# Router logits path: bias folded into the ScalarE copy, PE transpose instead of the fold matmul, VectorE reduction of the hi and lo halves, and renumbered ranking semaphore

A Trainium2 kernel in raw Bass, reviewed for correctness before it was run.

## The reference

~~~python
import numpy as np
import jax
import jax.numpy as jnp
def _softmax(x, axis=-1):
    return jax.nn.softmax(x, axis=axis)
def _gelu(x):
    return jax.nn.gelu(x, approximate=True)
def _silu(x):
    return jax.nn.silu(x)
def _sigmoid(x):
    return jax.nn.sigmoid(x)
def _layernorm(x, axis=-1, eps=1e-05):
    m = jnp.mean(x, axis=axis, keepdims=True)
    v = jnp.var(x, axis=axis, keepdims=True)
    return (x - m) / jnp.sqrt(v + eps)
def _scatter_add(tgt, idx, src, axis=0):
    return tgt.at[idx].add(src)
def _segment_sum(src, seg, n):
    return jax.ops.segment_sum(src, seg, n)
kernel_name = 'mk_seq_preln_d1_jaxref_r4_ac9fea'
def setup_inputs(seed: int=0):
    np.random.seed(seed)
    _w = jnp.asarray
    def _L0_attn_setup():
        import jax, jax.numpy as jnp
        import numpy as np
        MODEL_DIM = 256
        NUM_HEADS = 16
        HEAD_DIM = MODEL_DIM // NUM_HEADS
        WINDOW_SIZE = 64
        BATCH = 1
        SEQ_LEN = 1024
        def local_causal_bias(seq_len, window_size, dtype):
            i = jnp.arange(seq_len)[:, None]
            j = jnp.arange(seq_len)[None, :]
            allowed = (j <= i) & (j > i - window_size)
            neg_inf = jnp.array(-jnp.inf, dtype=dtype)
            return jnp.where(allowed, jnp.array(0.0, dtype=dtype), neg_inf)
        key = jax.random.key(seed)
        k_h, k_q, k_k, k_v, k_o = jax.random.split(key, 5)
        s = 1.0 / np.sqrt(MODEL_DIM)
        hidden = jax.random.normal(k_h, (BATCH, SEQ_LEN, MODEL_DIM), dtype=jnp.float32)
        Wq = jax.random.normal(k_q, (MODEL_DIM, MODEL_DIM), dtype=jnp.float32) * s
        Wk = jax.random.normal(k_k, (MODEL_DIM, MODEL_DIM), dtype=jnp.float32) * s
        Wv = jax.random.normal(k_v, (MODEL_DIM, MODEL_DIM), dtype=jnp.float32) * s
        Wo = jax.random.normal(k_o, (MODEL_DIM, MODEL_DIM), dtype=jnp.float32) * s
        return {'hidden': hidden, 'Wq': Wq, 'Wk': Wk, 'Wv': Wv, 'Wo': Wo}
    _L0_attn_in = _L0_attn_setup()
    def _L0_ffn_setup():
        import jax, jax.numpy as jnp
        import numpy as np
        H = 256
        I = 128
        E = 8
        K = 2
        SI = I * 2
        B, S = (2, 256)
        def _mlp(x, gw, uw, dw):
            return jax.nn.silu(x @ gw.T) * (x @ uw.T) @ dw.T
        key = jax.random.key(seed)
        ks = jax.random.split(key, 9)
        s = 0.02
        return {'x': jax.random.normal(ks[0], (B, S, H), jnp.float32), 'gate_w': jax.random.normal(ks[1], (E, H), jnp.float32) * s, 'lb_bias': jnp.zeros((E,), jnp.float32), 'expert_gate_w': jax.random.normal(ks[2], (E, I, H), jnp.float32) * s, 'expert_up_w': jax.random.normal(ks[3], (E, I, H), jnp.float32) * s, 'expert_down_w': jax.random.normal(ks[4], (E, H, I), jnp.float32) * s, 'shared_gate_w': jax.random.normal(ks[5], (SI, H), jnp.float32) * s, 'shared_up_w': jax.random.normal(ks[6], (SI, H), jnp.float32) * s, 'shared_down_w': jax.random.normal(ks[7], (H, SI), jnp.float32) * s}
    _L0_ffn_in = _L0_ffn_setup()
    _d = {'L0_attn_hidden': _L0_attn_in['hidden'], 'L0_attn_Wq': _L0_attn_in['Wq'], 'L0_attn_Wk': _L0_attn_in['Wk'], 'L0_attn_Wv': _L0_attn_in['Wv'], 'L0_attn_Wo': _L0_attn_in['Wo'], 'L0_ffn_gate_w': _L0_ffn_in['gate_w'], 'L0_ffn_lb_bias': _L0_ffn_in['lb_bias'], 'L0_ffn_expert_gate_w': _L0_ffn_in['expert_gate_w'], 'L0_ffn_expert_up_w': _L0_ffn_in['expert_up_w'], 'L0_ffn_expert_down_w': _L0_ffn_in['expert_down_w'], 'L0_ffn_shared_gate_w': _L0_ffn_in['shared_gate_w'], 'L0_ffn_shared_up_w': _L0_ffn_in['shared_up_w'], 'L0_ffn_shared_down_w': _L0_ffn_in['shared_down_w']}
    _x0 = _d['L0_attn_hidden']
    _d['L0_attn_hidden'] = jax.random.normal(jax.random.fold_in(jax.random.key(seed), 1), (4, 1024, 256), dtype=_x0.dtype)
    del _x0
    return _d
def reference(L0_attn_hidden, L0_attn_Wq, L0_attn_Wk, L0_attn_Wv, L0_attn_Wo, L0_ffn_gate_w, L0_ffn_lb_bias, L0_ffn_expert_gate_w, L0_ffn_expert_up_w, L0_ffn_expert_down_w, L0_ffn_shared_gate_w, L0_ffn_shared_up_w, L0_ffn_shared_down_w):
    def _L0_attn_ref(hidden, Wq, Wk, Wv, Wo):
        import jax, jax.numpy as jnp
        import numpy as np
        MODEL_DIM = 256
        NUM_HEADS = 16
        HEAD_DIM = MODEL_DIM // NUM_HEADS
        WINDOW_SIZE = 64
        BATCH = 1
        SEQ_LEN = 1024
        def local_causal_bias(seq_len, window_size, dtype):
            i = jnp.arange(seq_len)[:, None]
            j = jnp.arange(seq_len)[None, :]
            allowed = (j <= i) & (j > i - window_size)
            neg_inf = jnp.array(-jnp.inf, dtype=dtype)
            return jnp.where(allowed, jnp.array(0.0, dtype=dtype), neg_inf)
        B, S, D = hidden.shape
        def proj(x, W):
            y = jnp.einsum('bsd,ed->bse', x, W)
            return y.reshape(B, S, NUM_HEADS, HEAD_DIM).transpose(0, 2, 1, 3)
        q = proj(hidden, Wq)
        k = proj(hidden, Wk)
        v = proj(hidden, Wv)
        scale = 1.0 / np.sqrt(HEAD_DIM)
        bias = local_causal_bias(S, WINDOW_SIZE, hidden.dtype)
        scores = jnp.einsum('bhqd,bhkd->bhqk', q, k) * scale + bias
        attn = jax.nn.softmax(scores, axis=-1)
        out = jnp.einsum('bhqk,bhkd->bhqd', attn, v)
        out = out.transpose(0, 2, 1, 3).reshape(B, S, D)
        return jnp.einsum('bsd,ed->bse', out, Wo)
    def _L0_ffn_ref(x, gate_w, lb_bias, expert_gate_w, expert_up_w, expert_down_w, shared_gate_w, shared_up_w, shared_down_w):
        import jax, jax.numpy as jnp
        import numpy as np
        H = 256
        I = 128
        E = 8
        K = 2
        SI = I * 2
        B, S = (2, 256)
        def _mlp(x, gw, uw, dw):
            return jax.nn.silu(x @ gw.T) * (x @ uw.T) @ dw.T
        b, s, h = x.shape
        xf = x.reshape(-1, h)
        logits = xf @ gate_w.T + lb_bias
        scores = jax.nn.sigmoid(logits.astype(jnp.float32))
        topw, topi = jax.lax.top_k(scores, K)
        topw = (topw / (topw.sum(-1, keepdims=True) + 1e-08)).astype(x.dtype)
        out = jnp.zeros_like(xf)
        for e in range(E):
            m = topi == e
            sel = m.any(axis=-1)
            cnt = m.sum()
            wmean = (topw * m).sum() / jnp.maximum(cnt, 1).astype(topw.dtype)
            y = _mlp(xf, expert_gate_w[e], expert_up_w[e], expert_down_w[e])
            out = out + jnp.where(sel[:, None], y * wmean, jnp.zeros((), x.dtype))
        out = out.reshape(b, s, h)
        out = out + _mlp(x, shared_gate_w, shared_up_w, shared_down_w)
        return out
    x = L0_attn_hidden
    x = x + _L0_attn_ref(_layernorm(x, axis=-1), L0_attn_Wq, L0_attn_Wk, L0_attn_Wv, L0_attn_Wo)
    x = x + _L0_ffn_ref(_layernorm(x, axis=-1), L0_ffn_gate_w, L0_ffn_lb_bias, L0_ffn_expert_gate_w, L0_ffn_expert_up_w, L0_ffn_expert_down_w, L0_ffn_shared_gate_w, L0_ffn_shared_up_w, L0_ffn_shared_down_w)
    return x
_drawn_inputs = setup_inputs
def setup_inputs(seed=0):
    import zlib
    import numpy as np
    out = dict(_drawn_inputs(seed))
    spreads = {'L0_ffn_lb_bias': (0.0, 0.8)}
    factors = {'L0_ffn_gate_w': 8.0,
     'L0_ffn_expert_gate_w': 6.958,
     'L0_ffn_expert_up_w': 6.864,
     'L0_ffn_expert_down_w': 6.879,
     'L0_ffn_shared_gate_w': 3.461,
     'L0_ffn_shared_up_w': 3.425,
     'L0_ffn_shared_down_w': 3.429}
    for name, (base, spread) in spreads.items():
        noise = np.random.default_rng([zlib.crc32(name.encode()), seed]).standard_normal(out[name].shape)
        drawn = base * np.exp(spread * noise) if base else spread * noise
        out[name] = jnp.asarray(drawn.astype(out[name].dtype))
    for name, factor in factors.items():
        out[name] = (out[name] * factor).astype(out[name].dtype)
    return out
~~~

## The kernel before

This version passed the check below.

Parts that the change does not touch are left out, as marked.

~~~python
from contextlib import ExitStack
import concourse.bass as bass
from concourse import mybir
F32 = mybir.dt.float32
F32R = mybir.dt.float32r
I32 = mybir.dt.int32
BF16 = mybir.dt.bfloat16
ALU = mybir.AluOpType
ACT = mybir.ActivationFunctionType
AX = mybir.AxisListType
P = 128
D = 256
KT = D // P
H, HD = 16, 16
WIN = 64
GT = 256
TPG = GT // P
BPG = GT // WIN
HPT = P // HD
QH = HPT // 2
E = 8
EI = 128
MASKED = -1.0e30
EPS = 1e-5
K = 2
ZR = D + 16
def expert_tiles(T):
    return (K * T + E * (P - 1)) // P
def expert_packs(T):
    return -(-expert_tiles(T) // 8)
def constants(T):
    at, c = {}, 0
    for name, n in (("token", T // P), ("before", P), ("region", E), ("expert", E), ("lower", E * E),
                    ("upto", E * E), ("tile_rows", T // P), ("tile", expert_tiles(T)), ("choice", K), ("quad", HPT // 2), ("index", 1), ("octal", 8 * expert_packs(T)), ("fold", E)):
        at[name] = (c, n)
        c += n
    return at, c
def layer(nc, x, wqkvo, wgate, bias, wffn, identity, consts, out):
    T = x.shape[0]
    NT = T // P
    NG = T // GT
    GPB = 1024 // GT
    XC = 8
    NS = wffn.shape[1] - E
    NTS = expert_tiles(T)
    REGION = T + P
    GA = 5
    NU = 3
    NW = E + NS
    at, NCONST = constants(T)
    with ExitStack() as ctx:
        def sb(name, shape, dt=F32):
            return ctx.enter_context(nc.sbuf_tensor(name, shape, dt))
        def sem(name):
            return ctx.enter_context(nc.semaphore(name))
# ... lines 56 to 106 left out
        slots = sb("slots", [P, TPG, E])
        slot = sb("slot", [P, GPB, K, TPG], I32)
        fill = sb("fill", [P, ZR])
        fill_at = sb("fill_at", [P, E], I32)
        counts = sb("counts", [P, 4, E])
        tile_e, tile_w = sb("tile_e", [P, NTS]), sb("tile_w", [P, NTS])
        NPK = expert_packs(T)
        tile_digits, tile_packs = sb("tile_digits", [P, 8 * NPK]), sb("tile_packs", [P, NPK], I32)
        tile_sums = sb("tile_sums", [P, NPK])
        tile_row = sb("tile_row", [P, NTS + 1], I32)
        dest = sb("dest", [P, 8], I32)
        wD = sb("wD", [P, NS, 2 * P])
        parts = sb("parts", [2 * E, GT])
        wAflat = wA[:, :, :, :, :].rearrange("p a w k c -> p (a w k c)")
        z1 = wAflat[:, 0:2 * 2 * D].rearrange("p (b a c) -> p b a c", b=2, a=2)
        hT = wAflat[:, 2048:2048 + 2 * 2 * P].rearrange("p (b a c) -> p b a c", b=2, a=2)
        ps = ctx.enter_context(nc.psum_tensor("ps", [P, 8, 512], F32))
        S = [ps[:, 2 * i:2 * i + 2, :] for i in range(2)]
        yo = vm[:, :, :, :, :].rearrange("p a t h d -> p (a t h d)").rearrange("p (b c) -> p b c", b=8)
        vtflat = vt[:, :, :, :, :].rearrange("p a t h d -> p (a t h d)")
        hf = vtflat[:, 0:NU * GT].rearrange("p (a c) -> p a c", a=NU)
        sg = vtflat[:, NU * GT:2 * NU * GT].rearrange("p (a c) -> p a c", a=NU)
        h1 = vtflat[:, 1536:1536 + 4 * P].rearrange("p (a b c) -> p a b c", a=2, b=2)
        ya = [flat[:, c:c + K * TPG * D].rearrange("p (t j d) -> p j t d", j=K, t=TPG) for flat, n in (
            (bd[:, :, :, :, :, :].rearrange("p a m n h q -> p (a m n h q)"), 4),
            (z[:, :, :, :].rearrange("p g t c -> p (g t c)"), 2), (wraw, 2))
            for c in range(0, n * K * TPG * D, K * TPG * D)]
        NY = len(ya)
# ... lines 135 to 141 left out
        few = probs[:, 1, 704:704 + E * NT].rearrange("p (e k) -> p e k", e=E)
        def const(name):
            return cst[:, at[name][0]:at[name][0] + at[name][1]]
        s_zt = [sem(f"zT_loaded_{i}") for i in range(5)]
# ... lines 146 to 150 left out
        PV, RT, BANK_A, BANK_B = 4, 5, 6, 7
# ... lines 152 to 155 left out
        LAST = BPG * NG - 1
# ... lines 157 to 189 left out
        s_rc, s_o, s_oTp = sem("reciprocals"), sem("o_ready"), sem("oT_in_psum")
        s_oTh, s_oTl = sem("oT_hi"), sem("oT_lo")
        s_wo, s_x2 = sem("attention_out_in_psum"), sem("x2_ready")
        s_zTp, s_zTh, s_zTl = sem("zT_in_psum"), sem("zT_hi"), sem("zT_lo")
        s_lgp, s_lg = sem("logits_in_psum"), sem("logits_ready")
        s_zst = sem("zT_stored")
        s_tok = sem("tokens_numbered")
        s_pl = sem("places_step")
        s_rk, s_cum, s_sl, s_ix, s_sc = (sem("ranking_step"), sem("places_in_psum"), sem("places_copied"),
                                         sem("slots_ready"), [sem(f"rows_scattered_{i}") for i in range(GPB)])
        s_dg, s_tb, s_dw, s_wb = (sem("table_columns"), sem("table_in_psum"), sem("weight_column"), sem("tile_weights_in_psum"))
        s_lgT, s_lgc = sem("logits_by_experts_in_psum"), sem("logits_by_experts_copied")
        s_wD = sem("shared_down_weights_loaded")
        s_cnt, s_fo, s_fill, s_tab, s_tw = (sem("counts_in_psum"), sem("fill_places"), sem("tiles_filled"),
                                            sem("tile_table"), sem("tile_weights"))
        s_zin, s_ysc = [sem(f"rows_loaded_{i}") for i in range(8)], [sem(f"rows_out_{i}") for i in range(8)]
        s_T, s_zh, s_zl = sem("rows_transposed"), sem("rows_hi"), sem("rows_lo")
        s_g1, s_s1, s_h1 = sem("tile_gate_up"), sem("tile_silu"), sem("tile_hidden")
        s_hT, s_hTh, s_hTl = sem("hidden_transposed"), sem("hiddenT_hi"), sem("hiddenT_lo")
        s_d1, s_y1, s_ds = sem("tile_out"), sem("tile_scaled"), sem("tile_places")
        s_ya = [sem(f"expert_rows_{i}") for i in range(NY)]
        s_yy, s_cb = sem("expert_rows_together"), sem("expert_rows_added")
        s_wG = sem("router_weights_split")
        s_esc = sem("router_scores")
        s_rt, s_cs, s_tot = sem("routing_step"), sem("column_sums"), sem("totals_in_psum")
# ... lines 215 to 218 left out
        z_slots = nc.dram_tensor("z_slots", (E * REGION + P, ZR), F32, kind="Internal").ap()
        y_rows = nc.dram_tensor("y_rows", (K * T, D), F32, kind="Internal").ap()
        zT_dram = nc.dram_tensor("zT_scratch", (NG, P, 2 * KT * GT), F32, kind="Internal").ap()
# ... lines 222 to 231 left out
        def sweep(eng, step, prologue, epilogue):
# ... lines 233 to 235 left out
            epilogue()
        def sweep_tiles(eng, tile, begin=None):
            def eight(q):
                if begin:
# ... lines 240 to 246 left out
        XPC = NT // XC
        with nc.Block() as block:
            @block.sync
            def _(eng):
                xv = x.rearrange("(t p) d -> p t d", p=P)
                eng.dma_start(xs[:, 0:TPG, :], xv[:, 0:TPG, :]).then_inc(s_x0, 16)
                eng.dma_start(wraw[:, 0:1024], wqkvo[:, 0:1024]).then_inc(s_w, 16)
                eng.dma_start(identf[:, :], identity).then_inc(s_id, 16)
                eng.dma_start(xs[:, TPG:XPC, :], xv[:, TPG:XPC, :]).then_inc(s_x[0], 16)
                eng.dma_start(cst[:, :], consts).then_inc(s_const, 16)
                eng.dma_start(wraw[:, 1024:2048], wqkvo[:, 1024:2048]).then_inc(s_w2, 16)
                eng.dma_start(graw[:, :, :], wgate).then_inc(s_const, 16)
                eng.dma_start(biasb[:, :], bias.partition_broadcast(P)).then_inc(s_const, 16)
                def load_x(i):
                    eng.dma_start(xs[:, i * XPC:(i + 1) * XPC, :],
# ... lines 262 to 351 left out
            def _(eng):
# ... lines 353 to 360 left out
                def rstd_of(which, value):
                    eng.wait_ge(s_st[which], TPG * value)
                    if which == 0:
                        after(eng, s_yz[0], TPG * (value - 1))
                        eng.tensor_tensor(minus_mean[:, 0, :], mv[:, 0, :, 0], minus1[:, :], ALU.mult).then_inc(s_mm, 1)
                    eng.tensor_tensor(rstd[:, which, :], mv[:, which, :, 1], epsb[:, :], ALU.add).then_inc(s_ve[which], 1)
                    eng.wait_ge(s_ve[which], value)
                    eng.tensor_tensor(rstd[:, which, :], rstd[:, which, :], mhalf[:, :], ALU.pow).then_inc(s_rs[which], 1)
                    if which == 0:
                        eng.wait_ge(s_rs[0], value)
                        eng.wait_ge(s_mm, value)
                        eng.tensor_tensor(minus_mean[:, 1, :], minus_mean[:, 0, :], rstd[:, 0, :], ALU.mult).then_inc(s_sh, 1)
                chain(eng.memset(neglo[:, :, :], 0.0))
                eng.memset(shift[:, :, :], 0.0).then_inc(s_pad, 1)
# ... lines 375 to 385 left out
                eng.wait_ge(s_id, 16)
                eng.tensor_copy(identb[:, :], identf[:, :]).then_inc(s_masks, 1)
                eng.memset(onesb[:, :], 1.0).then_inc(s_masks, 1)
                chain(eng.memset(onesf[:, :], 1.0))
                rstd_of(0, 2)
                eng.wait_ge(s_const, 48)
                chain(eng.tensor_copy(before[:, :], const("before")))
                chain(eng.memset(fill[:, 0:D], 0.0))
                chain(eng.memset(fill[:, D:D + 1], 1.0 * K * T))
                chain(eng.memset(fill[:, D + 1:D + 2], -1.0))
                chain(eng.memset(fill[:, D + 2:ZR], 0.0))
                chain(eng.memset(z[:, :, :, D + 2:ZR].rearrange("p g t c -> p (g t) c"), 0.0))
                eng.memset(seen[:, :], 0.0).then_inc(s_setup, 1)
                eng.wait_ge(s_setup, 1)
                def places(G, c):
                    eng.wait_ge(s_rk, 8 * (G + 1))
                    eng.tensor_tensor(picked[:, K, :, :], chosen[:, G % 2, 0, :, :],
                                      const("expert").unsqueeze(1).to_broadcast([P, TPG, E]), ALU.mult).then_inc(s_pl, 1)
                    eng.wait_ge(s_sl, G + 1)
                    eng.tensor_tensor(picked[:, 0:K, :, :], slots[:, :, :].unsqueeze(1).to_broadcast([P, K, TPG, E]),
                                      chosen[:, G % 2, :, :, :], ALU.mult).then_inc(s_pl, 1)
                    eng.tensor_tensor(seen[:, :], seen[:, :], sel[:, TPG * G, :], ALU.add).then_inc(s_pl, 1)
                    eng.wait_ge(s_pl, 8 * G + 3)
                    eng.tensor_tensor(seen[:, :], seen[:, :], sel[:, TPG * G + 1, :], ALU.add).then_inc(s_pl, 1)
                    for n, w in ((5, 4), (6, 2), (7, 1)):
                        eng.tensor_tensor(picked[:, :, :, 0:w], picked[:, :, :, 0:w], picked[:, :, :, w:2 * w],
                                          ALU.add).then_inc(s_pl, 1)
                        eng.wait_ge(s_pl, 8 * G + n)
                    eng.tensor_copy(slot[:, c, :, :], picked[:, 0:K, :, 0]).then_inc(s_ix, 1)
# ... lines 415 to 466 left out
            def _(eng):
# ... lines 468 to 524 left out
                def maxima_T(b, n):
                    eng.wait_ge(s_R, b + 1)
                    if n is not None:
                        eng.wait_ge(s_nm, b)
                    eng.transpose(ps[:, RT, 0:P], rmax[:, (n or 0) % 2, :], identf[:, :]).then_inc(s_RT, 1)
                def shift_of(b, g, n):
                    eng.wait_ge(s_mr[n % 2], 32 * (2 * g + n // 2 + 1))
# ... lines 532 to 554 left out
                def oT_of(b):
                    eng.wait_ge(s_o, b + 1)
                    eng.transpose(ps[:, pv_bank(b), 0:P], o[:, :], identf[:, :]).then_inc(s_oTp, 1)
                def wo_of(G, tiles=range(TPG)):
                    if 0 in tiles:
# ... lines 560 to 578 left out
                        after(eng, s_lg, G)
                        transposes(z[:, c], BANK_B, s_zTp)
                def logits_by_experts(G):
                    eng.wait_ge(s_zTl, G + 1)
                    for k in range(KT):
                        for a in range(2):
                            mm = eng.matmul(ps[0:2 * E, BANK_B, 0:GT], wG[:, a, k, :, :].rearrange("p a e -> p (a e)"),
                                            zT[:, a, k, :], start=(k == 0 and a == 0), stop=(k == KT - 1 and a == 1))
                    mm.then_inc(s_lgT, 1)
                def logits_of(G):
                    eng.wait_ge(s_lgc, G + 1)
                    for t in range(TPG):
                        mm = eng.matmul(ps[:, BANK_B, GT + E * t:GT + E * (t + 1)], parts[:, t * P:(t + 1) * P],
                                        const("fold")[0:2 * E, :], start=True, stop=True)
                    mm.then_inc(s_lgp, 1)
                def places_of(G):
                    eng.wait_ge(s_rk, 8 * (G + 1))
                    after(eng, s_ix, G)
                    one = [sel[:, bass.ds(TPG * G + t, 1), :].rearrange("p o e -> p (o e)") for t in range(TPG)]
                    out = [ps[:, RT, 256 + E * t:256 + E * (t + 1)] for t in range(TPG)]
                    eng.matmul(out[0], before[:, :], one[0], start=True, stop=False)
                    eng.matmul(out[0], onesb[:, :], seen[:, :], start=False, stop=True)
                    eng.matmul(out[1], before[:, :], one[1], start=True, stop=False)
                    eng.matmul(out[1], onesb[:, :], one[0], start=False, stop=False)
                    eng.matmul(out[1], onesb[:, :], seen[:, :], start=False, stop=True).then_inc(s_cum, 1)
                def step(g, turn, place, par, old, ahead):
                    for n in range(BPG):
                        b = BPG * g + n
                        n2, par2 = (n + 1) % BPG, par if n < BPG - 1 else 1 - par
# ... lines 608 to 646 left out
                        if n == 1 and not ahead:
                            logits_of(g - 2)
                            eng.wait_ge(s_lg, g - 1)
                        if n in (1, 2) and old:
                            wo_of(g - 1, (n - 1,))
# ... lines 652 to 706 left out
                def epilogue():
# ... lines 708 to 721 left out
                    logits_by_experts(NG - 2)
                    zT_of(NG - 1, GPB - 1)
                    logits_of(NG - 2)
                    down(0)
                    eng.wait_ge(s_x2, TPG * (NG - 1) + 1)
                    gate_up(2)
                    places_of(NG - 2)
                    eng.wait_ge(s_lg, NG - 1)
                    logits_by_experts(NG - 1)
                    down(1)
                    logits_of(NG - 1)
                    gate_up(3)
                    eng.wait_ge(s_rk, 8 * NG)
                    eng.wait_ge(s_ix, NG - 1)
                    for n, column in enumerate((sel[:, NT - 2, :], sel[:, NT - 1, :], seen[:, :])):
                        mm = eng.matmul(ps[:, RT, 288:288 + E], onesb[:, :], column, start=n == 0, stop=n == 2)
                    mm.then_inc(s_cnt, 1)
                    places_of(NG - 1)
                    gate_up(4)
                    eng.wait_ge(s_x2, TPG * NG)
                    down(2)
                    gate_up(5)
                    down(3)
                    eng.wait_ge(s_dg, 1)
                    eng.matmul(ps[:, BANK_B, 64:64 + 2 * NTS], onesf[:, :], probs[:, 0, 64:64 + 2 * NTS],
                               start=True, stop=True).then_inc(s_tb, 1)
                    gate_up(6)
                    down(4)
# ... lines 750 to 753 left out
                    eng.wait_ge(s_cs, 1)
                    eng.matmul(ps[:, BANK_B, 0:E], onesf[:, :], wsum, start=True, stop=True).then_inc(s_tot, 1)
                    gate_up(8)
                    eng.wait_ge(s_dw, 1)
                    eng.matmul(ps[:, BANK_B, 256:256 + NTS], onesf[:, :], diag[2], start=True, stop=True).then_inc(s_wb, 1)
                    down(6)
                    gate_up(9)
# ... lines 761 to 777 left out
                def hidden_T(t, q, m):
# ... lines 779 to 781 left out
                    after(eng, s_hTl, t - 1)
                    eng.transpose(ps[:, 6 + m % 2, 0:P], h1[:, m % 2, 1, :], identf[:, :]).then_inc(s_hT, 1)
                def tile_down(t, q, m):
                    e = expert_of(t)
# ... lines 786 to 789 left out
                    product(ps[:, 2 + m % 2, 0:D], lambda a: hT[:, m % 2, a, :],
                            lambda b: weights(e, b, 4 * P, 6 * P), True, True).then_inc(s_d1, 1)
                def tile(q, m):
                    if 8 * q + m + 2 < NTS:
                        rows_T(*later(q, m, 2))
# ... lines 795 to 821 left out
            def _(eng):
                def flat(ap):
                    return ap.rearrange("p a k c -> p (a k c)")
                def hi_of(dst, src_bank, s_in, s_out, G):
                    eng.wait_ge(s_in, G + 1)
                    eng.copy(dst, ps[:, src_bank, :].rearrange("p (a c) -> p a c", a=2)).then_inc(s_out, 1)
                def v_copy(G, par, parts=(0, 1, 2, 3)):
                    if isinstance(G, int) and G == 0:
                        eng.wait_ge(s_v1, 4)
# ... lines 831 to 834 left out
                    if 1 in parts:
                        eng.copy(vm[64:P, par, :, :, 0:HD], src[0:64])
                        eng.copy(vm[0:64, par, 1, :, 0:HD], src[64:P, 0])
                        eng.copy(vm[0:64, 1 - par, 0, :, 0:HD], src[64:P, 1]).then_inc(s_v, 1)
                def q_copy(G):
                    eng.wait_ge(s_qp, G + 1)
                    eng.copy(qs[:, :], ps[:, BANK_A, :]).then_inc(s_qs, 1)
                    eng.wait_ge(s_qs, G + 1)
                def q_by_heads(G, par, heads, last=QH - 1):
# ... lines 844 to 859 left out
                def pv_copy(b):
                    eng.wait_ge(s_pv, b + 1)
                    dst = pvs_of_last if pv_bank(b) != PV else pvs[:, :]
                    eng.copy(dst, ps[:, pv_bank(b), 0:2 * KT * WIN]).then_inc(s_pvc, 1)
                def oT_hi(b, n):
                    eng.wait_ge(s_oTp, b + 1)
                    eng.copy(oT[:, 0, :, n, :], ps[:, pv_bank(b), 0:P].rearrange("p (c q) -> p c q", c=2)).then_inc(s_oTh, 1)
                def normalise_y(G):
                    eng.wait_ge(s_sh, G + 1)
                    for t in range(TPG):
                        eng.activation(y[:, t, :], xs[:, TPG * G + t, :], ACT.Identity, bias=minus_mean[:, 1, t:t + 1],
                                       scale=rstd[:, 0, t:t + 1]).then_inc(s_yz[0], 1)
                def logits_copy(G):
                    eng.wait_ge(s_lgT, G + 1)
                    after(eng, s_lgp, G)
                    eng.copy(parts[:, :], ps[0:2 * E, BANK_B, 0:GT]).then_inc(s_lgc, 1)
                def zT_hi(G, stored):
                    if stored:
                        eng.wait_ge(s_zst, 16 * G)
                    if isinstance(G, int) and G == NG - 1:
                        eng.wait_ge(s_lgp, NG - 1)
                        hi_of(zT[:, 0, :, :], PV, s_zTp, s_zTh, G)
                    else:
                        hi_of(zT[:, 0, :, :], BANK_B, s_zTp, s_zTh, G)
                def step(g, turn, place, par, old, ahead):
                    for n in range(BPG):
                        if old == 0 and n == 0:
                            eng.wait_ge(s_wAl, 4)
# ... lines 888 to 904 left out
                        if n == 3 and 2 <= g < NW + 2:
                            w = g - 2
                            eng.wait_ge(s_wf[w % 2], 16 * (w // 2 + 1))
                            eng.copy(wF[0][:, weights_at(w), :], wraw_of[:, w % 2, :]).then_inc(s_wFh, 1)
                        if n == 3 and ahead == 2:
                            hi_of(yT[:, 0, :, :], BANK_A, s_yTp, s_yTh, g + 2)
# ... lines 911 to 916 left out
                        if n == 1 and ahead:
                            q_by_heads(g + 1, 1 - par, (3,))
                            eng.wait_ge(s_k, g + 1)
                            eng.copy(kT[:, 1 - par, :, 0, :], kT[:, par, :, BPG, :]).then_inc(s_halo, 1)
                        if n == 2 and ahead:
                            v_copy(g + 1, 1 - par, (1, 2, 3))
# ... lines 923 to 944 left out
                def silu_of(i):
                    eng.wait_ge(s_gu, i + 1)
                    after(eng, s_hf, i - 2)
                    eng.activation(sg[:, i % NU, :], ps[:, unit_banks[i % NU], 0:GT], ACT.Silu).then_inc(s_sg, 1)
                    if i % NS == NS - 1:
                        load_zt(i)
                def epilogue():
                    pv_copy(LAST)
                    eng.wait_ge(s_wo, TPG * (NG - 1))
                    oT_hi(LAST - 1, BPG - 2)
                    oT_hi(LAST, BPG - 1)
                    silu_of(0)
                    zT_hi(NG - 2, True)
                    silu_of(1)
                    logits_copy(NG - 2)
                    zT_hi(NG - 1, True)
                    silu_of(2)
                    logits_copy(NG - 1)
                    for i in range(3, 5):
                        silu_of(i)
                    eng.wait_ge(s_rk, 8 * NG)
                    eng.activation(esc, logits[:, :, :], ACT.Sigmoid).then_inc(s_esc, 1)
                    for i in range(5, NS * GA):
                        silu_of(i)
                sweep(eng, step, prologue, epilogue)
                def rows_hi(t, q, m):
                    eng.wait_ge(s_T, t + 1)
                    after(eng, s_g1, t - 1)
                    eng.copy(z1[:, m % 2, 0, :], ps[:, 4 + m % 2, 0:D]).then_inc(s_zh, 1)
                rows_hi(0, 0, 0)
                rows_hi(1, 0, 1)
                eng.wait_ge(s_wo, TPG * NG)
                eng.wait_ge(s_zst, 16 * NG)
# ... lines 978 to 985 left out
                def hidden_hi(t, q, m):
                    eng.wait_ge(s_hT, t + 1)
                    after(eng, s_d1, t - 1)
                    eng.copy(hT[:, m % 2, 0, :], ps[:, 6 + m % 2, 0:P]).then_inc(s_hTh, 1)
                def scaled(t, q, m):
                    eng.wait_ge(s_d1, t + 1)
                    after(eng, s_ysc[m], 16 * q)
                    w = tile_w[:, t:t + 1] if isinstance(t, int) else tile_w[:, bass.ds(t, 1)]
                    eng.activation(yo[:, m, :], ps[:, 2 + m % 2, 0:D], ACT.Copy, scale=w).then_inc(s_y1, 1)
                def tile(q, m):
                    if 8 * q + m + 2 < NTS:
                        rows_hi(*later(q, m, 2))
# ... lines 998 to 1009 left out
            def _(eng):
                def lo_of(dst, hi, src_bank, s_in, s_out, G):
                    eng.wait_ge(s_in, G + 1)
                    eng.tensor_tensor(dst, ps[:, src_bank, :].rearrange("p (a c) -> p a c", a=2), f(hi),
                                      ALU.subtract).then_inc(s_out, 1)
                def statistics(which, G, first=range(TPG), last=True):
                    for t in first:
                        eng.bn_stats(stats[:, which, t, :], xs[:, bass.ds(TPG * G + t, 1), :].rearrange("p o d -> p (o d)")
# ... lines 1018 to 1023 left out
                def normalise(which, G, c=0):
# ... lines 1025 to 1030 left out
                    if which == 1:
                        eng.tensor_copy(z[:, c, :, D], cst[:, bass.ds(TPG * G, TPG)]).then_inc(s_tok, 1)
                def maxima(b, n):
                    eng.wait_ge(s_S, b + 1)
                    eng.tensor_reduce(rmax[:, n % 2, 0:32], S[n % 2].rearrange("p a (c q) -> p (a c) q", q=32), AX.X,
                                      ALU.max, apply_transpose=True).then_inc(s_R, 1)
                def neg_max(b, n):
                    eng.wait_ge(s_RT, b + 1)
                    eng.tensor_reduce(negm[:, n % 2, :], ps[0:32, RT, 0:P].rearrange("p (g q) -> p q g", g=4), AX.X,
                                      ALU.max, negate=True).then_inc(s_nm, 1)
                    eng.wait_ge(s_nm, b + 1)
                    eng.tensor_tensor(neglob[:, n % 2, :, 1], negm[:, n % 2, :], negmb[:, n % 2, :, 1],
                                      ALU.subtract).then_inc(s_nl, 1)
                def o_of(b):
# ... lines 1045 to 1050 left out
                    eng.tensor_tensor(o[:, :].rearrange("p (h d) -> p h d", h=HPT), by_rows[:, :, 0:HD],
                                      rden[:, :].unsqueeze(2).to_broadcast([P, HPT, HD]), ALU.mult).then_inc(s_o, 1)
                def oT_lo(b, n):
                    eng.wait_ge(s_oTh, b + 1)
                    eng.tensor_tensor(oT[:, 1, :, n, :], ps[:, pv_bank(b), 0:P].rearrange("p (c q) -> p c q", c=2), f(oT[:, 0, :, n, :]),
                                      ALU.subtract).then_inc(s_oTl, 1)
                def residual(G):
                    eng.wait_ge(s_wo, TPG * (G + 1))
                    for t in range(TPG):
                        xt = xs[:, TPG * G + t, :]
                        eng.tensor_tensor(xt, xt, ps[:, BANK_B, t * D:(t + 1) * D], ALU.add).then_inc(s_x2, 1)
                    eng.wait_ge(s_x2, TPG * (G + 1))
                def residual_of_last(t):
                    eng.wait_ge(s_wo, TPG * (NG - 1) + t + 1)
                    xt = xs[:, NT - TPG + t, :]
                    eng.tensor_tensor(xt, xt, ps[:, wo_banks[t], t * D:(t + 1) * D], ALU.add).then_inc(s_x2, 1)
                    eng.wait_ge(s_x2, TPG * (NG - 1) + t + 1)
                def split_weights(w, half):
                    eng.wait_ge(s_wFh, w + 1)
                    c = slice(3 * P * half, 3 * P * (half + 1))
                    eng.tensor_tensor(wF[1][:, weights_at(w), c], wraw_of[:, w % 2, c], f(wF[0][:, weights_at(w), c]),
                                      ALU.subtract).then_inc(s_wFl, 1)
                def logits_add(G):
                    eng.wait_ge(s_lgp, G + 1)
                    eng.tensor_copy(logits[:, bass.ds(TPG * G, TPG), :],
                                    ps[:, BANK_B, GT:GT + TPG * E].rearrange("p (t e) -> p t e", t=TPG)).then_inc(s_lg, 1)
                def link(ins, value):
                    ins.then_inc(s_rk, 1)
                    eng.wait_ge(s_rk, value)
                def comparisons(G, first=True, last=True):
                    lg = logits[:, bass.ds(TPG * G, TPG), :]
                    other = lg.unsqueeze(2).to_broadcast([P, TPG, E, E])
                    own = lg.unsqueeze(3).to_broadcast([P, TPG, E, E])
                    lower = const("lower").rearrange("p (e f) -> p e f", e=E).unsqueeze(1).to_broadcast([P, TPG, E, E])
                    if first:
                        eng.wait_ge(s_lg, G + 1)
                        link(eng.tensor_tensor(lg, lg, biasb[:, :].unsqueeze(1).to_broadcast([P, TPG, E]), ALU.add), 8 * G + 1)
                        eng.tensor_tensor(cmp_gt[:, :, :, :], other, own, ALU.is_gt).then_inc(s_rk, 1)
                    if last:
                        link(eng.tensor_tensor(cmp_eq[:, :, :, :], other, own, ALU.is_equal), 8 * G + 3)
                        link(eng.tensor_tensor(cmp_eq[:, :, :, :], cmp_eq[:, :, :, :], lower, ALU.mult), 8 * G + 4)
                def ranks(G):
                    link(eng.tensor_tensor(cmp_gt[:, :, :, :], cmp_gt[:, :, :, :], cmp_eq[:, :, :, :], ALU.add), 8 * G + 5)
                    link(eng.tensor_reduce(rank[:, :, :], cmp_gt[:, :, :, :], AX.X, ALU.add), 8 * G + 6)
                    after(eng, s_ix, G - 1)
                    eng.tensor_scalar(sel[:, bass.ds(TPG * G, TPG), :], rank[:, :, :], 1.0 * K, None,
                                      ALU.is_lt).then_inc(s_rk, 1)
                    eng.tensor_tensor(chosen[:, G % 2, :, :, :], rank[:, :, :].unsqueeze(1).to_broadcast([P, K, TPG, E]),
                                      const("choice").unsqueeze(2).unsqueeze(3).to_broadcast([P, K, TPG, E]),
                                      ALU.is_equal).then_inc(s_rk, 1)
                def places_copy(G):
                    eng.wait_ge(s_cum, G + 1)
                    after(eng, s_ix, G)
                    eng.tensor_tensor(slots[:, :, :], ps[:, RT, 256:256 + TPG * E].rearrange("p (t e) -> p t e", e=E),
                                      const("region").unsqueeze(1).to_broadcast([P, TPG, E]), ALU.add).then_inc(s_sl, 1)
                def last_blocks(g, n):
                    b = BPG * g + n
# ... lines 1108 to 1165 left out
                def prologue():
# ... lines 1167 to 1184 left out
                    eng.wait_ge(s_const, 48)
                    for h in range(2, QH):
                        eng.tensor_scalar(bd[:, 0, :, :, h, :], qs[:, :].rearrange("p (m n q) -> p m n q", m=KT, n=BPG),
                                          const("quad")[:, h:h + 1], None, ALU.mult).then_inc(s_bd2, 1)
                    normalise(0, 1)
                    eng.wait_ge(s_pad, 2)
                    maxima(0, 0)
                    neg_max(0, 0)
                    weights_lo(3)
                    lo_of(yT[:, 1, :, :], yT[:, 0, :, :], BANK_A, s_yTh, s_yTl, 1)
                    eng.wait_ge(s_x[1], 16)
                    statistics(0, 2)
                    eng.memset(f(wG[:, 1, :, 1, :]), 0.0).then_inc(s_wG, 1)
                    eng.tensor_copy(wG[:, 0, :, 0, :], graw[:, :, :]).then_inc(s_wG, 1)
                    eng.tensor_copy(wG[:, 1, :, 0, :], graw[:, :, :]).then_inc(s_wG, 1)
                    eng.wait_ge(s_wG, 3)
                    eng.tensor_tensor(wG[:, 0, :, 1, :], graw[:, :, :], f(wG[:, 0, :, 0, :]), ALU.subtract).then_inc(s_wG, 1)
                def hidden_of(i):
                    eng.wait_ge(s_sg, i + 1)
                    after(eng, s_yd, i - 2)
                    u = i % NU
                    eng.tensor_tensor(hf[:, u, :], sg[:, u, :], ps[:, unit_banks[u], GT:2 * GT], ALU.mult).then_inc(s_hf, 1)
                def accumulate(g):
                    eng.wait_ge(s_yd, NS * (g + 1))
                    if g >= NG - 2:
                        eng.wait_ge(s_cb, g + 1)
                    xg = xs[:, TPG * g:TPG * (g + 1), :].rearrange("p t d -> p (t d)")
                    eng.tensor_tensor(xg, xg, ps[:, 2 + (g + GA) % 2, :], ALU.add).then_inc(s_acc, 1)
                count = [0]
                def chain(ins):
# ... lines 1215 to 1218 left out
                def count_tiles():
                    eng.wait_ge(s_cnt, 1)
                    eng.wait_ge(s_pv, BPG * NG)
                    chain(eng.tensor_copy(tokens, ps[:, RT, 288:288 + E]))
                    eng.tensor_tensor(fill_at[:, :], tokens, const("region"), ALU.add).then_inc(s_fo, 1)
                    chain(eng.tensor_tensor(few, tokens.unsqueeze(2).to_broadcast([P, E, NT]),
                                           const("tile_rows").unsqueeze(1).to_broadcast([P, E, NT]), ALU.is_gt))
# ... lines 1226 to 1229 left out
                def tile_table():
# ... lines 1231 to 1236 left out
                    eng.tensor_scalar(diag[0], identf[:, 0:NTS], e_col, None, ALU.mult)
                    eng.tensor_scalar(diag[1], identf[:, 0:NTS], row_col, None, ALU.mult).then_inc(s_dg, 1)
                def tile_places():
                    eng.memset(tile_row[:, NTS:NTS + 1], 0)
# ... lines 1241 to 1253 left out
                def weight_sums():
                    chain(eng.tensor_scalar(token_sum, token_sum, 1e-8, None, ALU.add))
                    chain(eng.reciprocal(token_sum, token_sum))
                    chain(eng.tensor_tensor(esc, esc, token_sum.unsqueeze(2).to_broadcast([P, NT, E]), ALU.mult))
                    eng.tensor_reduce(wsum, esc.rearrange("p t e -> p e t"), AX.X, ALU.add).then_inc(s_cs, 1)
                def mean_weights():
                    eng.wait_ge(s_tot, 1)
# ... lines 1261 to 1347 left out
                def combined(g):
# ... lines 1349 to 1351 left out
                    eng.tensor_tensor(xs[:, TPG * g:TPG * (g + 1), :], xs[:, TPG * g:TPG * (g + 1), :],
                                      ya[g % NY][:, 0, :, :], ALU.add).then_inc(s_cb, 1)
                turn_of = [max(5 * g // 4 + 3, 2 * (g - GA) + 3) for g in range(NG - 2)] + [NS * (NG - GA) - 1] * 2
                for n in range(NS * (NG - GA)):
# ... lines 1356 to 1363 left out
def kernel(**inputs):
# ... lines 1365 to 1383 left out
    T = x.shape[0] * x.shape[1]
    e, p = np.arange(E), np.arange(P)
    values = {
        "token": K * (p[:, None] + P * np.arange(T // P)),
        "before": p[:, None] < p,
        "region": e * (T + P),
        "expert": e,
        "lower": (e[:, None] > e).reshape(-1),
        "upto": (e[:, None] >= e).reshape(-1),
        "tile_rows": P * np.arange(T // P),
        "tile": np.arange(expert_tiles(T)),
        "choice": np.arange(K),
        "quad": p[:, None] // HD % QH == np.arange(QH),
        "index": p[:, None],
        "octal": 8 ** (np.arange(8 * expert_packs(T)) % 8),
        "fold": p[:, None] % E == np.arange(E),
    }
    at, n = constants(T)
    consts = np.zeros((P, n), np.float32)
    for name, (c, w) in at.items():
        consts[:, c:c + w] = values[name]
    arrays = {
        "x": x.reshape(-1, D),
        "wqkvo": wqkvo.reshape(P, -1),
        "wgate": transposed(a["L0_ffn_gate_w"]),
        "bias": a["L0_ffn_lb_bias"],
        "wffn": np.stack(ffn, 1),
        "identity": np.eye(P, dtype=np.float32),
# ... lines 1412 to 1415 left out
    args = [nc.dram_tensor(k, v.shape, my.dt.from_np(v.dtype), kind="ExternalInput").ap() for k, v in arrays.items()]
    args.append(nc.dram_tensor("out", arrays["x"].shape, my.dt.float32, kind="ExternalOutput").ap())
# ... lines 1418 to 1421 left out
~~~

## The change

The router logits come off the PE as sixteen rows by tokens: eight from the high weight half and eight from the low. The change adds the bias during the PSUM-to-SBUF copy, through a per-partition `bias_col` that is zero on rows 8 to 15. A zero-padded `parts` tile is then turned to token order with two 128×128 transposes, and one VectorE reduction adds the two halves straight into `logits`. This removes the `fold` constant and the separate bias add, so ranking takes seven steps per group instead of eight.

~~~diff
--- before.py
+++ after.py
@@ -30,9 +30,9 @@
     return -(-expert_tiles(T) // 8)
 def constants(T):
     at, c = {}, 0
     for name, n in (("token", T // P), ("before", P), ("region", E), ("expert", E), ("lower", E * E),
-                    ("upto", E * E), ("tile_rows", T // P), ("tile", expert_tiles(T)), ("choice", K), ("quad", HPT // 2), ("index", 1), ("octal", 8 * expert_packs(T)), ("fold", E)):
+                    ("upto", E * E), ("tile_rows", T // P), ("tile", expert_tiles(T)), ("choice", K), ("quad", HPT // 2), ("index", 1), ("octal", 8 * expert_packs(T))):
         at[name] = (c, n)
         c += n
     return at, c
 def layer(nc, x, wqkvo, wgate, bias, wffn, identity, consts, out):
@@ -115,9 +115,10 @@
         tile_sums = sb("tile_sums", [P, NPK])
         tile_row = sb("tile_row", [P, NTS + 1], I32)
         dest = sb("dest", [P, 8], I32)
         wD = sb("wD", [P, NS, 2 * P])
-        parts = sb("parts", [2 * E, GT])
+        parts = sb("parts", [P, GT])
+        bias_col = sb("bias_col", [P, 1])
         wAflat = wA[:, :, :, :, :].rearrange("p a w k c -> p (a w k c)")
         z1 = wAflat[:, 0:2 * 2 * D].rearrange("p (b a c) -> p b a c", b=2, a=2)
         hT = wAflat[:, 2048:2048 + 2 * 2 * P].rearrange("p (b a c) -> p b a c", b=2, a=2)
         ps = ctx.enter_context(nc.psum_tensor("ps", [P, 8, 512], F32))
@@ -198,8 +199,9 @@
         s_rk, s_cum, s_sl, s_ix, s_sc = (sem("ranking_step"), sem("places_in_psum"), sem("places_copied"),
                                          sem("slots_ready"), [sem(f"rows_scattered_{i}") for i in range(GPB)])
         s_dg, s_tb, s_dw, s_wb = (sem("table_columns"), sem("table_in_psum"), sem("weight_column"), sem("tile_weights_in_psum"))
         s_lgT, s_lgc = sem("logits_by_experts_in_psum"), sem("logits_by_experts_copied")
+        s_bc = sem("bias_by_experts")
         s_wD = sem("shared_down_weights_loaded")
         s_cnt, s_fo, s_fill, s_tab, s_tw = (sem("counts_in_psum"), sem("fill_places"), sem("tiles_filled"),
                                             sem("tile_table"), sem("tile_weights"))
         s_zin, s_ysc = [sem(f"rows_loaded_{i}") for i in range(8)], [sem(f"rows_out_{i}") for i in range(8)]
@@ -397,9 +399,9 @@
                 chain(eng.memset(z[:, :, :, D + 2:ZR].rearrange("p g t c -> p (g t) c"), 0.0))
                 eng.memset(seen[:, :], 0.0).then_inc(s_setup, 1)
                 eng.wait_ge(s_setup, 1)
                 def places(G, c):
-                    eng.wait_ge(s_rk, 8 * (G + 1))
+                    eng.wait_ge(s_rk, 7 * (G + 1))
                     eng.tensor_tensor(picked[:, K, :, :], chosen[:, G % 2, 0, :, :],
                                       const("expert").unsqueeze(1).to_broadcast([P, TPG, E]), ALU.mult).then_inc(s_pl, 1)
                     eng.wait_ge(s_sl, G + 1)
                     eng.tensor_tensor(picked[:, 0:K, :, :], slots[:, :, :].unsqueeze(1).to_broadcast([P, K, TPG, E]),
@@ -587,13 +589,12 @@
                     mm.then_inc(s_lgT, 1)
                 def logits_of(G):
                     eng.wait_ge(s_lgc, G + 1)
                     for t in range(TPG):
-                        mm = eng.matmul(ps[:, BANK_B, GT + E * t:GT + E * (t + 1)], parts[:, t * P:(t + 1) * P],
-                                        const("fold")[0:2 * E, :], start=True, stop=True)
+                        mm = eng.transpose(ps[:, BANK_B, GT + P * t:GT + P * (t + 1)], parts[:, t * P:(t + 1) * P], identf[:, :])
                     mm.then_inc(s_lgp, 1)
                 def places_of(G):
-                    eng.wait_ge(s_rk, 8 * (G + 1))
+                    eng.wait_ge(s_rk, 7 * (G + 1))
                     after(eng, s_ix, G)
                     one = [sel[:, bass.ds(TPG * G + t, 1), :].rearrange("p o e -> p (o e)") for t in range(TPG)]
                     out = [ps[:, RT, 256 + E * t:256 + E * (t + 1)] for t in range(TPG)]
                     eng.matmul(out[0], before[:, :], one[0], start=True, stop=False)
@@ -730,9 +731,9 @@
                     logits_by_experts(NG - 1)
                     down(1)
                     logits_of(NG - 1)
                     gate_up(3)
-                    eng.wait_ge(s_rk, 8 * NG)
+                    eng.wait_ge(s_rk, 7 * NG)
                     eng.wait_ge(s_ix, NG - 1)
                     for n, column in enumerate((sel[:, NT - 2, :], sel[:, NT - 1, :], seen[:, :])):
                         mm = eng.matmul(ps[:, RT, 288:288 + E], onesb[:, :], column, start=n == 0, stop=n == 2)
                     mm.then_inc(s_cnt, 1)
@@ -871,9 +872,12 @@
                                        scale=rstd[:, 0, t:t + 1]).then_inc(s_yz[0], 1)
                 def logits_copy(G):
                     eng.wait_ge(s_lgT, G + 1)
                     after(eng, s_lgp, G)
-                    eng.copy(parts[:, :], ps[0:2 * E, BANK_B, 0:GT]).then_inc(s_lgc, 1)
+                    if G == 0:
+                        eng.wait_ge(s_bc, 3)
+                    eng.activation(parts[0:2 * E, :], ps[0:2 * E, BANK_B, 0:GT], ACT.Identity,
+                                   bias=bias_col[0:2 * E, :]).then_inc(s_lgc, 1)
                 def zT_hi(G, stored):
                     if stored:
                         eng.wait_ge(s_zst, 16 * G)
                     if isinstance(G, int) and G == NG - 1:
@@ -961,9 +965,9 @@
                     silu_of(2)
                     logits_copy(NG - 1)
                     for i in range(3, 5):
                         silu_of(i)
-                    eng.wait_ge(s_rk, 8 * NG)
+                    eng.wait_ge(s_rk, 7 * NG)
                     eng.activation(esc, logits[:, :, :], ACT.Sigmoid).then_inc(s_esc, 1)
                     for i in range(5, NS * GA):
                         silu_of(i)
                 sweep(eng, step, prologue, epilogue)
@@ -1071,10 +1075,11 @@
                     eng.tensor_tensor(wF[1][:, weights_at(w), c], wraw_of[:, w % 2, c], f(wF[0][:, weights_at(w), c]),
                                       ALU.subtract).then_inc(s_wFl, 1)
                 def logits_add(G):
                     eng.wait_ge(s_lgp, G + 1)
-                    eng.tensor_copy(logits[:, bass.ds(TPG * G, TPG), :],
-                                    ps[:, BANK_B, GT:GT + TPG * E].rearrange("p (t e) -> p t e", t=TPG)).then_inc(s_lg, 1)
+                    by_tokens = ps[:, BANK_B, GT:GT + TPG * P].rearrange("p (t c) -> p t c", t=TPG)
+                    eng.tensor_reduce(logits[:, bass.ds(TPG * G, TPG), :], by_tokens[:, :, 0:2 * E].rearrange("p t (a e) -> p t e a", a=2),
+                                      AX.X, ALU.add).then_inc(s_lg, 1)
                 def link(ins, value):
                     ins.then_inc(s_rk, 1)
                     eng.wait_ge(s_rk, value)
                 def comparisons(G, first=True, last=True):
@@ -1083,16 +1088,15 @@
                     own = lg.unsqueeze(3).to_broadcast([P, TPG, E, E])
                     lower = const("lower").rearrange("p (e f) -> p e f", e=E).unsqueeze(1).to_broadcast([P, TPG, E, E])
                     if first:
                         eng.wait_ge(s_lg, G + 1)
-                        link(eng.tensor_tensor(lg, lg, biasb[:, :].unsqueeze(1).to_broadcast([P, TPG, E]), ALU.add), 8 * G + 1)
                         eng.tensor_tensor(cmp_gt[:, :, :, :], other, own, ALU.is_gt).then_inc(s_rk, 1)
                     if last:
-                        link(eng.tensor_tensor(cmp_eq[:, :, :, :], other, own, ALU.is_equal), 8 * G + 3)
-                        link(eng.tensor_tensor(cmp_eq[:, :, :, :], cmp_eq[:, :, :, :], lower, ALU.mult), 8 * G + 4)
+                        link(eng.tensor_tensor(cmp_eq[:, :, :, :], other, own, ALU.is_equal), 7 * G + 2)
+                        link(eng.tensor_tensor(cmp_eq[:, :, :, :], cmp_eq[:, :, :, :], lower, ALU.mult), 7 * G + 3)
                 def ranks(G):
-                    link(eng.tensor_tensor(cmp_gt[:, :, :, :], cmp_gt[:, :, :, :], cmp_eq[:, :, :, :], ALU.add), 8 * G + 5)
-                    link(eng.tensor_reduce(rank[:, :, :], cmp_gt[:, :, :, :], AX.X, ALU.add), 8 * G + 6)
+                    link(eng.tensor_tensor(cmp_gt[:, :, :, :], cmp_gt[:, :, :, :], cmp_eq[:, :, :, :], ALU.add), 7 * G + 4)
+                    link(eng.tensor_reduce(rank[:, :, :], cmp_gt[:, :, :, :], AX.X, ALU.add), 7 * G + 5)
                     after(eng, s_ix, G - 1)
                     eng.tensor_scalar(sel[:, bass.ds(TPG * G, TPG), :], rank[:, :, :], 1.0 * K, None,
                                       ALU.is_lt).then_inc(s_rk, 1)
                     eng.tensor_tensor(chosen[:, G % 2, :, :, :], rank[:, :, :].unsqueeze(1).to_broadcast([P, K, TPG, E]),
@@ -1193,8 +1197,12 @@
                     weights_lo(3)
                     lo_of(yT[:, 1, :, :], yT[:, 0, :, :], BANK_A, s_yTh, s_yTl, 1)
                     eng.wait_ge(s_x[1], 16)
                     statistics(0, 2)
+                    eng.memset(parts[:, :], 0.0).then_inc(s_bc, 1)
+                    eng.tensor_tensor(rank[:, 0, :], biasb[:, :], identf[:, 0:E], ALU.mult).then_inc(s_bc, 1)
+                    eng.wait_ge(s_bc, 2)
+                    eng.tensor_reduce(bias_col[:, :], rank[:, 0, :], AX.X, ALU.add).then_inc(s_bc, 1)
                     eng.memset(f(wG[:, 1, :, 1, :]), 0.0).then_inc(s_wG, 1)
                     eng.tensor_copy(wG[:, 0, :, 0, :], graw[:, :, :]).then_inc(s_wG, 1)
                     eng.tensor_copy(wG[:, 1, :, 0, :], graw[:, :, :]).then_inc(s_wG, 1)
                     eng.wait_ge(s_wG, 3)
@@ -1395,9 +1403,8 @@
         "choice": np.arange(K),
         "quad": p[:, None] // HD % QH == np.arange(QH),
         "index": p[:, None],
         "octal": 8 ** (np.arange(8 * expert_packs(T)) % 8),
-        "fold": p[:, None] % E == np.arange(E),
     }
     at, n = constants(T)
     consts = np.zeros((P, n), np.float32)
     for name, (c, w) in at.items():
~~~

## The check

The check is the build for the chip, then a run in the instruction-level simulator with its race detector on. The run must end, and the outputs must be finite and agree with the reference within bounds. The ways it can end:

A. it passes
B. a data race: two accesses to the same memory (SBUF, PSUM or DRAM) that nothing orders, a PSUM bank conflict among them
C. a semaphore race: a wait that different increments can meet, or an increment or clear that is not ordered with a wait and can change what the wait sees
D. deadlock or hang: instructions wait on each other for ever, whether the build finds the cycle, the simulator stops, or the run times out
E. NaN or inf turns up in an output or on the way
F. wrong values: finite, but they differ from the reference by more than the check allows
G. a read of memory that was never written or still holds another tile's data, or an access out of bounds
H. the build refuses the kernel: no space, an operand or instruction that the hardware rules do not allow, or a check of the builder such as low-precision accumulation
I. the chip stops the program with an error

## The review, before the run

**Ranking counts (`s_rk`), the riskiest edit.** Per group the increments are now `cmp_gt` (1), `cmp_eq` (2), the `lower` multiply (3), the add (4), the `rank` reduce (5), `sel` (6) and `chosen` (7).
- The links wait for 7G+2, 7G+3, 7G+4 and 7G+5, which match those positions.
- `places`, `places_of`, the count matmul and the sigmoid now wait for 7(G+1) or 7·NG. No visible wait keeps the factor 8; `8 * G + 3` in `places` belongs to `s_pl`.
- A stale wait in omitted lines would hang or race. That is a residual risk.

**Dropped link.** `cmp_gt` is now the first instruction, directly after `eng.wait_ge(s_lg, G + 1)`, so its read of `lg` is ordered after the reduction. The previous reader of `cmp_gt` was the linked `rank` reduce. The next write of `rank` follows the 7G+2 wait, which covers the previous `sel` and `chosen`.

**`parts`.** The tile has 128 rows and the copy writes only 0 to 15, but the transpose reads all 128.
- `eng.memset(parts[:, :], 0.0)` fills the rest, so no NaN reaches the PE.
- The order is memset, `s_bc`, ScalarE `wait_ge(s_bc, 3)`, `s_lgc`, PE. Three increments exist, so 3 requires all of them.
- Reuse is guarded by `after(eng, s_lgp, G)`. Rows 16 to 127 are never written again.

**`if G == 0`.** This matters if G could be a loop expression. The same ScalarE `step` uses `2 <= g < NW + 2` and indexes with `w % 2`, so g is a Python integer. The wait is issued once, and later copies follow it in program order. VectorE's prologue does not depend on that copy, so there is no cycle.

**`bias_col`.** `biasb * identf[:, 0:E]` summed over eight columns gives bias[p] for p<8 and 0 elsewhere. The bias is therefore added once, in the high rows.
- `biasb` is covered by the earlier `wait_ge(s_const, 48)`.
- `identf` has no visible wait on VectorE. `neg_max(0, 0)` comes earlier and waits on `s_RT`, whose PE transpose reads `identf`, so the load is ordered transitively.
- The scratch is `rank[:, 0, :]`, with `wait_ge(s_bc, 2)` between write and read. Its declaration is omitted. A bf16 `rank` would round the bias, but the default here is F32 and it already receives an add reduction.

**BANK_B.** The result grows from columns 256–271 to 256–511; 256+2·128=512 just fits the bank.
- The earlier zT contents have been consumed, because `logits_by_experts` waits on `s_zTl`.
- Of the visible bank users, zT and wo span these columns already, and the table, totals and tile-weights matmuls come later in the epilogue. `zT_of` has `after(eng, s_lg, G)`; `logits_by_experts(NG - 1)` follows `wait_ge(s_lg, NG - 1)`.
- In the epilogue `zT_of(NG - 1, ...)` sits between the two logits steps, but `zT_hi` shows that it uses PV.
- The table matmul waits on `s_dg`, which VectorE raises after the last logits read.
- The Trainium skill's PSUM page says packed transposes in one bank are fine, since nothing accumulates. The old `start=True` matmul cleared the same bank and quadrants.

**Layout.** Rows are `(a e)`. After the transpose, column a·8+e of each 128-column block holds that row. `"p t (a e) -> p t e a"` with an X reduction yields [P, 2, 8], matching `logits`. Only the written columns 0–15 are read.

**Numerics.** FP32 transposes with `identf` are already used for `rmax`, `o` and `h1`. Only the addition order changes. The sigmoid still sees biased logits.

**Space.** `parts` costs the same per partition, because fewer partitions reserve the same bytes. `bias_col` is offset by eight fewer constant columns. One more semaphore looks affordable. `fold` is removed on both sides.

**Least trust:** the omitted lines, namely any unseen `s_rk` wait, the dtype of `rank`, and any BANK_B use inside 272–511.

Chances: A 88, B 4, C 1, D 2, E 0, F 3, G 1, H 1, I 0.

Forecast: A.

## The result

The version passed the check. It also gave the right result on a Trainium2 chip.

## Which parts matter

Each of these was run through the same check:

- the change without its part at lines 875 to 965 (from `eng.copy(parts[:, :], ps[0:2 * E, BANK_B, 0:GT]).then_inc(s_lgc, 1)`) of the kernel before: was refused by the build ("AssertionError: tensor_copy partition size mismatch: AP[0] has 128 partitions, AP[1] has 16 partitions /   line 970, in _: sweep(eng, step, prologue, epilogue) /   line 237, in sweep: step(g, g // GPB, g % GPB, g % 2, min(g, 3), min(NG - 1 - g, 2))")
- the change without its part at lines 1197 to 1399 (from `eng.memset(f(wG[:, 1, :, 1, :]), 0.0).then_inc(s_wG, 1)`) of the kernel before: deadlocked ("DeadlockException: Deadlock detected! / simulate(): machine quiescent with 52 timeline(s) still parked — deadlock: /   core 0 I-10638: parked on SemWait { wait: SyncWait { sync_type: semaphore, id: 192, ant_name: Some("bias_by_experts"), wait_mode: sem_ge_imm, wait_value: Some(3), wait_reg: None }, receive_overhead_ns: 8 }")

## Why

**Semaphore `s_rk`.** Removing the bias add takes one increment out of each group. Seven remain: `cmp_gt`, `cmp_eq`, the `lower` multiply, the add, the `rank` reduction, `sel` and `chosen`. The links wait for 7G+2 to 7G+5, and the consumers wait for `7 * (G + 1)`.

With T = 4096 there are 16 groups, so `s_rk` ends at 112. A forgotten `8 * NG` would wait for 128, which is never reached. A forgotten `8 * (G + 1)` would ask for more increments than the groups up to G bring, and for the last two groups (120 and 128) for a count that is never reached. Neither slip reached the simulator: the run without the ScalarE part kept `8 * NG` at the sigmoid, but the build refused it. The passing check means that no such wait blocked for ever in the omitted lines either.

**The removed link.** `cmp_gt` used to read `lg` after the linked bias add. It now follows `eng.wait_ge(s_lg, G + 1)`, and the `tensor_reduce` that writes `logits` raises `s_lg`. The 7G+2 wait needs both comparisons, so an unlinked `cmp_gt` is finished before `ranks` adds to it.

**`parts`.** The transposes read 128 partitions, while the activation writes 16. The prologue's `eng.memset(parts[:, :], 0.0)` fills the rest. The chain is memset, `s_bc`, ScalarE's `eng.wait_ge(s_bc, 3)`, `s_lgc`, then the transpose. Only three increments of `s_bc` exist, so 3 means all of them.

Without the memset, rows 16 to 127 would be unwritten memory. That case was not run alone, and the run without the prologue part stopped earlier.

**Two runs with a part left out.** Without the prologue part, nothing increments `s_bc`. The simulator reported an instruction parked on `bias_by_experts` with value 3, which is the wait in `logits_copy`. In the full version the increments stand in VectorE's prologue, which needs nothing from that copy, so there is no cycle.

Without the ScalarE part, the old `eng.copy(parts[:, :], ps[0:2 * E, BANK_B, 0:GT])` met the larger tile and the build refused it: 128 partitions against 16. The new code slices `parts[0:2 * E, :]`. These runs show that the edits depend on each other. They test neither the numbers nor the `s_rk` waits, because both stopped first.

**`if G == 0`.** The guard is decided while the kernel is built, so G must be known then. The tool text prints the call `step(g, g // GPB, g % GPB, g % 2, min(g, 3), min(NG - 1 - g, 2))`, and `step` branches on `2 <= g < NW + 2`, which agrees. Later copies follow the wait in ScalarE's order.

**Bias.** `biasb * identf[:, 0:E]` has its diagonal on partitions 0 to 7 and zero on 8 to 15. The bias therefore enters the high rows once. Had rows 8 to 15 carried it too, the reduction would have counted it twice. The inputs give `L0_ffn_lb_bias` a spread of 0.8, so the check exercises this path. The scratch `rank[:, 0, :]` is guarded by `s_bc` at 2. For group 0, its later overwrite follows through `s_lgc`, `s_lgp` and `s_lg`.

**BANK_B.** Two 128-column results from column 256 end at 512, exactly the bank's end. A third tile per group would not fit. VectorE reads after `s_lgp`, and `zT_of` waits through `after(eng, s_lg, G)`. In the epilogue, PE passes `eng.wait_ge(s_rk, 7 * NG)` before the table matmul, and that value comes only after the last logits were read.

**Layout.** Row a·8+e becomes column a·8+e. The view `"p t (a e) -> p t e a"` puts the two halves on the reduced axis, giving [P, 2, 8] as `logits` needs. Reducing over e instead would mix experts (not run).

The evidence does not settle which single line is indispensable within the prologue part, nor whether the change is faster.

## On a chip

A simulator pass leaves open how the chip's PSUM and PE behave when transposes share a bank with other results; the Trainium skill's "PSUM — Partial Sum Buffer" says packed transposes in one bank are fine because nothing accumulates. In this bank the accumulating `logits_by_experts` group is finished and copied out before the transposes start, since `logits_of` waits on `s_lgc`. The chip run gave the right result, which agrees with this. No timing is shown.

## The review in hindsight

The forecast was right. The deciding steps were the recount of `s_rk` (seven increments against 7G+2 to 7G+5 and `7 * (G + 1)`) and the chain from the `parts` memset through `s_bc` and `s_lgc` to the transpose. The deadlock in the run without the prologue part confirms that the `s_bc` wait depends on those three increments.

The reading of `if G == 0` was closed from code, by noting that `step` uses g in Python comparisons. The tool text later agreed. The column arithmetic for BANK_B, 256+2·128=512, and the bias on rows 0 to 7 only were worked out and not assumed.

For the table matmul the review used `s_dg`. The earlier `eng.wait_ge(s_rk, 7 * NG)` on PE is a shorter proof, since it already stands before that matmul in PE's own order. This is not an error.

## What to carry to other kernels

When a step is removed from a chain that counts on one semaphore, recount the increments per trip and check every consumer's multiplier on every engine, including the final wait. When a small tile is widened so that a full-size PE operation can read it, find the writer of the added rows, what orders that writer before the read, and every old whole-tile access whose shape no longer agrees. When a new wait is added, find all of its increments: the run without them deadlocked on exactly that wait.
